# A change to a kernel

A Trainium2 kernel in Tile. Each change is traced through the code before it is run; then its result is given, and at the end why.

## The inputs

From the reference program:

~~~python
kernel_name = 'mk_xattn_seq_d1_seqx_r4_c4c494'
~~~

The reference program's inputs, by name, type and shape:

~~~text
x: float32 [32, 128, 512]
ctx_2048: float32 [32, 128, 512]
L0_xattn_ln1_w: float32 [512]
L0_xattn_ln1_b: float32 [512]
L0_xattn_ln2_w: float32 [512]
L0_xattn_ln2_b: float32 [512]
L0_xattn_maa_x: float32 [512]
L0_xattn_maa_w1: float32 [512, 160]
L0_xattn_maa_w2: float32 [5, 32, 512]
L0_xattn_maa_stack: float32 [5, 512]
L0_xattn_time_decay: float32 [512]
L0_xattn_decay_w1: float32 [512, 64]
L0_xattn_decay_w2: float32 [64, 512]
L0_xattn_faaaa: float32 [32, 16]
L0_xattn_Wr: float32 [512, 512]
L0_xattn_Wk: float32 [512, 512]
L0_xattn_Wv: float32 [512, 512]
L0_xattn_Wg: float32 [512, 512]
L0_xattn_Wo: float32 [512, 512]
L0_xattn_gn_w: float32 [512]
L0_xattn_gn_b: float32 [512]
L0_xattn_ffn_maa_k: float32 [512]
L0_xattn_ffn_maa_r: float32 [512]
L0_xattn_ffn_Wk: float32 [512, 512]
L0_xattn_ffn_Wr: float32 [512, 512]
L0_xattn_ffn_Wv: float32 [512, 512]
~~~

## The kernel

This version passes the check below. Parts that the changes do not touch are left out, as marked.

~~~python
from contextlib import ExitStack
import concourse.bass as bass
import concourse.tile as tile
from concourse import mybir
from concourse.masks import make_identity
from concourse._compat import with_exitstack
F32 = mybir.dt.float32
I32 = mybir.dt.int32
AF = mybir.ActivationFunctionType
ALU = mybir.AluOpType
AX = mybir.AxisListType
P = 128
B, L, E = 32, 128, 512
H, S = 32, 16
NE = E // P
HE = P // S
GB = 4
NG = B // GB
N = GB * L
T2 = L // 2
DH = 8
NDH = S // DH
NU = NDH * (S + 1)
XM = 32
XD = 64
EPS = 1e-5
V_LN1W, V_LN1B, V_LN2W, V_LN2B, V_MAAX, V_MAA, V_TD, V_GNW, V_GNB, V_FK, V_FR = (
    0, 1, 2, 3, 4, 5, 10, 11, 12, 13, 14)
NV = 15
PE, DVE, ACT, POOL, SP = range(5)
PASS = 0.43
GAP = 0.034
PE_GAP = 0.04
PAIR = 2.45 * PASS
WINDOW, KEEP, WAKE = 3.41, 0.4, 0.7
LANDING = 2.0
HOP = (0.2, 0.05, 0.05, 0.04, 0.08)
EPSILON = 0.0397
DUE = {"rec": (-0.0, 1.1), "mix": (-1.199, -0.678), "proj": (-1.193, 1.513), "gate": (1.096, 1.348), "prep": (0.06, 0.276), "back": (1.128, 2.553), "last1": (-13.962, -9.529), "last2": (6.538, 25.524)}
class Buf:
    def __init__(self, t):
        self.t, self.written, self.last, self.open = t, {}, {}, True
    def __getitem__(self, i):
        return self.t[i]
class Op:
    def __init__(self, eng, us, r=(), w=(), alloc=(), need=None, port=False, end=(), xfer=0.0):
        self.eng, self.us, self.r, self.w, self.alloc = eng, us, r, w, alloc
        self.need, self.port, self.end, self.xfer = need, port, end, xfer
class Plan:
    def __init__(self, tags):
        self.tags = tags
        self.slots = {t: [None] * n for t, (_, n) in tags.items()}
        self.free = [0.0] * 5
        self.queue = [0.0] * 5
        self.port = 0.0
        self.window, self.busy, self.warm = 0.0, 0.0, False
        self.streams = []
    def add(self, gen, v0, v1, steps):
        st = [gen, None, 0, v0, (v1 - v0) / steps]
        self.streams.append(st)
        self.advance(st, None)
    def advance(self, st, bufs):
        try:
            st[1] = st[0].send(bufs)
            st[2] += 1
        except StopIteration:
            self.streams.remove(st)
    def start(self, op):
        if op.need is not None and not op.need():
            return None
        t = self.free[op.eng]
        if op.port:
            t = max(t, self.port)
        after = lambda when: max((x if e == op.eng else x + HOP[e] for e, x in when), default=0.0)
        for b, part in op.r:
            t = max(t, after(b.written.values() if part is None else [b.written.get(part, b.written.get(None, (0, 0.0)))]))
        for b, part in op.w:
            if isinstance(b, Buf):
                t = max(t, after(b.last.items() if part is None else [b.written.get(part, (0, 0.0))]))
        for n, tag in enumerate(op.alloc):
            i = self.slot(tag, op.alloc[:n].count(tag))
            if i is None:
# ... lines 83 to 86 left out
    def slot(self, tag, n=0):
        b = self.slots[tag]
        free = [i for i in range(len(b)) if b[i] is None or not b[i].open]
        free.sort(key=lambda i: max(b[i].last.values(), default=0.0) if b[i] else 0.0)
        return free[n] if len(free) > n else None
    def matmul_time(self, t, us):
        while t >= self.window + WINDOW:
            self.warm = self.busy > (KEEP if self.warm else WAKE) * WINDOW
            self.window += WINDOW
            self.busy = max(0.0, self.busy - WINDOW) if self.busy > WINDOW else 0.0
        us = (us if self.warm else 2 * us) + PE_GAP
        self.busy += us
        return us
    def run(self):
        while self.streams:
# ... lines 102 to 110 left out
            for tag in op.alloc:
                i = self.slot(tag)
                b = self.slots[tag][i] = Buf(self.tags[tag][0]())
                new.append(b)
            us = op.us
            if us and op.eng == PE:
                us = self.matmul_time(t, us)
            elif us and op.eng != SP:
                us += GAP
            end = t + us
            self.free[op.eng] = end
            if op.port:
                self.port = end
            eng = op.eng
            if op.xfer:
                self.queue[eng] = max(self.queue[eng], end) + op.xfer
                eng, end = SP, self.queue[eng] + LANDING
            for b, _ in op.r:
                b.last[eng] = max(b.last.get(eng, 0.0), end)
            for b, part in op.w:
                b = b if isinstance(b, Buf) else new[b]
                b.written[part] = max(b.written.get(part, (0, 0.0)), (eng, end), key=lambda x: x[1])
                b.last[eng] = max(b.last.get(eng, 0.0), end)
            for b in op.end:
                (b if isinstance(b, Buf) else new[b]).open = False
            self.due = st[3] + st[4] * st[2]
            self.advance(st, new)
    def pick(self, best):
        t0 = min(t for t, _ in best)
        return min((x for x in best if x[0] <= t0 + EPSILON), key=lambda x: x[1][3] + x[1][4] * x[1][2])
@with_exitstack
def rwkv6_block(ctx: ExitStack, tc: tile.TileContext, x, prev, s0, vecs, u, maa_w1, maa_w2,
                decay_w1, decay_w2, wr, wk, wv, wg, wo, fk, fr, fv, out):
    nc = tc.nc
    ctx.enter_context(tc.manual_schedule())
    const = ctx.enter_context(tc.tile_pool(name="const", bufs=1))
    big = ctx.enter_context(tc.tile_pool(name="big", bufs=1))
    ps = ctx.enter_context(tc.tile_pool(name="ps", bufs=1, space=bass.MemoryType.PSUM))
    dram = ctx.enter_context(tc.tile_pool(name="dram", bufs=1, space=bass.MemoryType.DRAM))
    count = [0]
    def tag(pool, shape, name, bufs):
        def make():
            count[0] += 1
            return pool.tile(shape, F32, tag=name, bufs=bufs, name=f"{name}_{count[0]}")
        return make, bufs
    spec = [
        (big, [P, GB, E], "x", 2), (big, [P, NE, E], "wt", 3),
        (big, [P, NE * GB, L + 1], "xnT", 1), (big, [P, NE, N], "sx", 1),
        (big, [P, NE, N], "mx", 3), (big, [P, NE, N], "ev", 1), (big, [P, N], "blk", 4),
        (big, [P, S, L], "w", 1), (big, [P, S, L], "r", 2), (big, [P, S, L], "k", 2), (big, [P, S, L], "v", 2),
        (big, [P, GB * H, S], "y", 1),
        (big, [P, S, T2], "w01", 1), (big, [P, S, S], "st", 2), (big, [P, L], "rk", 2), (big, [P, T2], "a10", 2),
        (big, [P, DH, L], "am", 1), (big, [P, DH, T2], "a", 2), (big, [P, DH, L], "rm", 2),
        (big, [P, 2, N], "tha", 1), (big, [P, N], "th", 2),
        (big, [P, GB, 6], "stats", 2), (big, [P, GB, 2], "mv", 2), (big, [P, GB], "rstd", 2), (big, [P, GB], "nb", 2),
        (dram, [P, N], "dgate", 4 * NE), (dram, [P, NE, E], "dwv", 1),
        (ps, [P, N], "ps", 4), (ps, [P, DH, T2], "sc", 2), (ps, [P, DH, P], "acc", 1),
    ]
    plan = Plan({name: tag(pool, shape, name, bufs) for pool, shape, name, bufs in spec})
    vec = const.tile([P, NV, NE], F32, name="vec")
    pv = const.tile([P, 2, NE, B], F32, name="pv")
    ffn = const.tile([P, 3, NE], F32, name="ffn")
    u_sb = const.tile([P, S], F32, name="u_sb")
    w1_sb = const.tile([P, NE, 7 * XM], F32, name="w1_sb")
    w2p = const.tile([P, 5, E // 2], F32, name="w2p")
    dw1_sb = const.tile([P, NE, 2, XD], F32, name="dw1_sb")
    dw2p = const.tile([P, E // 2], F32, name="dw2p")
    thb = Buf(const.tile([P, N], F32, name="thb"))
    ident = const.tile([P, P], F32, name="ident")
    mhalf = const.tile([P, GB], F32, name="mhalf")
    by_head = const.tile([P, P], F32, name="by_head")
    make_identity(nc, ident)
    nc.gpsimd.tensor_copy(by_head.rearrange("p (b e h) -> p b e h", b=GB, e=NE),
                          ident.rearrange("p (b h e) -> p b e h", b=GB, e=NE))
    nc.gpsimd.memset(mhalf, -0.5)
    nc.gpsimd.memset(thb.t, 0.0)
    nc.gpsimd.memset(w1_sb[:, :, 5 * XM : 6 * XM], 0.0)
    nc.vector.memset(w2p, 0.0)
    def constants():
        nc.sync.dma_start(out=vec, in_=vecs)
        nc.gpsimd.tensor_scalar(ffn[:, 0, :], vec[:, V_FK, :], -1.0, 1.0, ALU.mult, ALU.add)
        nc.gpsimd.tensor_scalar(ffn[:, 2, :], vec[:, V_FR, :], -1.0, 1.0, ALU.mult, ALU.add)
        nc.gpsimd.tensor_tensor(ffn[:, 1, :], ffn[:, 0, :], vec[:, V_LN2B, :], ALU.mult)
        nc.gpsimd.tensor_tensor(ffn[:, 0, :], ffn[:, 0, :], vec[:, V_LN2W, :], ALU.mult)
        nc.sync.dma_start(out=pv, in_=prev)
        halves = lambda w, h: w.rearrange("r (f h p) -> h r f p", h=2, p=P)[h]
        nc.sync.dma_start(out=w1_sb[:, :, 0 : 5 * XM], in_=maa_w1.rearrange("(c p) o -> p c o", p=P))
        for m in (1, 0, 2, 3, 4):
            for h, queue in enumerate((nc.sync, nc.scalar)):
                r = h * XD + (XM if m in (1, 3) else 0)
                queue.dma_start(out=w2p[r : r + XM, m, :].rearrange("r (f p) -> r f p", p=P),
                                in_=halves(maa_w2[m * XM : (m + 1) * XM, :], h))
            if m == 1:
                nc.sync.dma_start(out=dw1_sb[:, :, 0, :], in_=decay_w1.rearrange("(c p) o -> p c o", p=P))
                for h, queue in enumerate((nc.sync, nc.scalar)):
                    queue.dma_start(out=dw2p[h * XD : (h + 1) * XD, :].rearrange("r (f p) -> r f p", p=P),
                                    in_=halves(decay_w2, h))
        for e in range(NE):
            nc.sync.dma_start(out=lanes(u_sb, e), in_=u[e * HE : (e + 1) * HE, :].unsqueeze(0).to_broadcast([GB, HE, S]))
    def lanes(t, e):
        return t[e::NE]
    def col(v, e):
        return vec[:, v, e : e + 1]
    def bt(ap):
        return ap.rearrange("p (b t) -> p b t", t=L)
    def pair(ap):
        return ap.rearrange("p c (n j) -> p c n j", j=2)
    def load_x(g, need=None, bs=range(GB)):
        b0, b1 = bs[0], bs[-1] + 1
        (xt,) = yield Op(SP, 0.4, w=[(0, None)], alloc=["x"], xfer=part(4.5, bs), need=need)
        nc.sync.dma_start(out=xt[:, b0:b1, :], in_=x[g * GB + b0 : g * GB + b1].rearrange("b t e -> t b e"))
        return xt
    def weight(ap, need=None, after=()):
        (t,) = yield Op(SP, 0.4, r=[(b, None) for b in after], w=[(0, None)], alloc=["wt"], xfer=4.5, need=need)
        nc.sync.dma_start(out=t.t, in_=ap if after else ap.rearrange("(c p) o -> p c o", p=P))
        return t
    centered = []
    def center(w):
        wh = w.t.rearrange("p c (h d) -> p (c h) d", d=S)
        (am,) = yield Op(POOL, 2.4, r=[(w, None)], w=[(0, None)], alloc=["am"], port=True,
                         need=lambda: "xin" in data[0])
        t = am.t.rearrange("p d t -> p (d t)").rearrange("p (h d) -> p h d", d=S // 2)
        nc.gpsimd.tensor_tensor(t, wh[:, :, 0 : S // 2], wh[:, :, S // 2 : S], ALU.add)
        for n in (4, 2, 1):
            yield Op(POOL, 0.3 * n, w=[(am, None)], port=True)
            nc.gpsimd.tensor_tensor(t[:, :, 0:n], t[:, :, 0:n], t[:, :, n : 2 * n], ALU.add)
        yield Op(POOL, 0.4, w=[(am, None)], port=True)
        nc.gpsimd.tensor_scalar(t[:, :, 0:1], t[:, :, 0:1], -1.0 / S, None, ALU.mult)
        yield Op(POOL, 4.8, r=[(am, None)], w=[(w, None)], port=True, end=[am])
        nc.gpsimd.tensor_tensor(wh, wh, t[:, :, 0:1].to_broadcast([P, NE * H, S]), ALU.add)
        (dw,) = yield Op(SP, 0.4, r=[(w, None)], w=[(0, None)], alloc=["dwv"], xfer=4.5)
        nc.sync.dma_start(out=dw.t, in_=w.t)
        centered.append(dw)
    def part(us, bs):
        return us if len(bs) == GB else us * len(bs) / GB + 0.03
    def layernorm_T(g, src, sums, vw, vb, which, use, take, need=None, bs=range(GB)):
        b0, nb_ = bs[0], len(bs)
        bsl, cols = slice(b0, b0 + nb_), slice(b0 * L, (b0 + nb_) * L)
        if sums is None:
            xh = src
            stats, mv = yield Op(DVE, 0.88, r=[(src, b0)], w=[(0, b0), (1, b0)], alloc=["stats", "mv"])
            for b in bs:
                if b != b0:
                    yield Op(DVE, 0.88, r=[(src, b)], w=[(stats, b), (mv, b)])
                nc.vector.bn_stats(stats[:, b, :], src[:, b, :])
                nc.vector.bn_aggr(mv[:, b, :], stats[:, b, :])
            stats.open = False
            mean, var, scale = mv[:, bsl, 0], mv[:, bsl, 1], 1.0
        else:
            mv = sums
            yield Op(DVE, 0.16, r=[(mv, b) for b in bs], w=[(mv, "m")])
            mean, var, scale = mv[:, bsl, 0], mv[:, bsl, 1], 1.0 / E
            nc.vector.tensor_scalar(mean, mean, -1.0 / E, None, ALU.mult)
            xh = None
            for b in bs:
                if xh is None:
                    (xh,) = yield Op(ACT, 0.83, r=[(src, b), (mv, "m")], w=[(0, b), (mv, ("v", b))], alloc=["ev"])
                else:
                    yield Op(ACT, 0.83, r=[(src, b), (mv, "m")], w=[(xh, b), (mv, ("v", b))])
                nc.scalar.activation(xh[:, b, :], src[:, b, :], AF.Square, bias=mv[:, b, 0:1],
                                     accum_out=mv[:, b, 1:2])
        (rstd,) = yield Op(DVE, 0.16, r=[(mv, None)], w=[(0, None)], alloc=["rstd"], port=True)
        nc.vector.tensor_scalar(rstd[:, bsl], var, scale, EPS, ALU.mult, ALU.add)
        yield Op(POOL, 1.1, r=[(rstd, None)], w=[(rstd, None)], port=True)
        nc.gpsimd.tensor_tensor(rstd[:, bsl], rstd[:, bsl], mhalf[:, bsl], ALU.pow)
        (nb,) = yield Op(DVE, 0.16, r=[(mv, None), (rstd, None)], w=[(0, None)], alloc=["nb"], port=True, end=[mv])
        nc.vector.scalar_tensor_tensor(nb[:, bsl], mean, -1.0 if sums is None else 1.0, rstd[:, bsl], ALU.mult, ALU.mult)
        for b in bs:
            yield Op(ACT, 0.8, r=[(src, b), (nb, None), (rstd, None)], w=[(xh, b)])
            nc.scalar.activation(xh[:, b, :], src[:, b, :], AF.Identity, bias=nb[:, b : b + 1],
                                 scale=rstd[:, b : b + 1])
        rstd.open = nb.open = False
        (xnT,) = yield Op(ACT, 0.25, w=[(0, "p")], alloc=["xnT"], need=need)
        nc.scalar.copy(xnT[:, :, 0].rearrange("p (e b) -> p e b", b=GB)[:, :, bsl],
                       pv[:, 1 - which, :, g * GB + b0 : g * GB + b0 + nb_])
        late = []
        def evict(e, pt):
            yield Op(ACT, part(0.78, bs), r=[(pt, None)], w=[(xnT, e)])
            nc.scalar.activation(xnT[:, e * GB + b0 : e * GB + b0 + nb_, 1 : L + 1], bt(pt[:, cols]), AF.Identity,
                                 bias=col(vb, e), scale=col(vw, e))
            yield from use(xnT, e, pt, tiles)
        for e in range(NE):
            if e == 0:
                pt, *tiles = yield Op(PE, 0.11 * nb_, r=[(xh, None)], w=[(0, None)], alloc=["ps", *take])
            else:
                (pt,) = yield Op(PE, 0.11 * nb_, r=[(xh, None)], w=[(0, None)], alloc=["ps"])
            for b in bs:
                nc.tensor.transpose(pt[:, b * L : (b + 1) * L], xh[:, b, e * P : (e + 1) * P], ident)
            late.append((e, pt))
            if len(late) > 1:
                yield from evict(*late.pop(0))
        xh.open = False
        yield from evict(*late.pop(0))
        return (xnT, *tiles)
    def row(xnT, e, shift, bs=range(GB)):
        return xnT[:, e * GB + bs[0] : e * GB + bs[-1] + 1, shift : shift + L]
    def matmuls(p, w, xin, e, cols=slice(0, N)):
        for c in range(NE):
            nc.tensor.matmul(p, lhsT=w[:, c, e * P : (e + 1) * P], rhs=xin[:, c, cols], start=(c == 0), stop=(c == NE - 1))
    def side_by_side(pp, w, up, low):
        for p, h, t in zip(pp, (slice(0, XD), slice(XD, P)), (up, low)):
            nc.tensor.matmul(p.t, lhsT=w[h, :], rhs=t[h, :], start=True, stop=True)
    def to_lanes(d, name, src, e):
        for eng, queue, bs, end in ((SP, nc.sync, (0, 1), []), (ACT, nc.scalar, (2, 3), [src])):
            if name not in d:
                (d[name],) = yield Op(eng, 1.32, r=[(src, None)], w=[(0, (e, eng))], alloc=[name], xfer=1.2, end=end)
            else:
                yield Op(eng, 1.32, r=[(src, None)], w=[(d[name], (e, eng))], xfer=1.2, end=end)
            for b in bs:
                queue.dma_start(out=lanes(d[name].t[b * H : (b + 1) * H], e), in_=src[:, b * L : (b + 1) * L])
    def front_mix(g, d):
        xt = yield from load_x(g, (lambda: "x1" in data[g - 3]) if g > 2 else (lambda: "xin" in data[0]) if g else None)
        if g == 0:
            constants()
        need = (lambda: "ln2" in data[g - 3]) if g > 2 else None
        def use(xnT, e, pt, tiles):
            yield Op(ACT, 0.75, w=[(pt, None)])
            nc.scalar.activation(pt.t, pt.t, AF.Identity, bias=col(V_LN1B, e), scale=col(V_LN1W, e))
            sx, xin = tiles
            yield Op(DVE, 0.69, r=[(xnT, e), (xnT, "p"), (pt, None)], w=[(sx, e)])
            nc.vector.tensor_tensor(bt(sx[:, e, :]), row(xnT, e, 0), bt(pt.t), ALU.subtract)
            yield Op(DVE, 0.75, r=[(pt, None), (sx, e)], w=[(xin, e)], end=[pt])
            nc.vector.scalar_tensor_tensor(xin[:, e, :], sx[:, e, :], col(V_MAAX, e), pt.t, ALU.mult, ALU.add)
        xnT, sx, xin = yield from layernorm_T(g, xt, None, V_LN1W, V_LN1B, 0, use, ("sx", "mx"), need)
        d["xin"] = True
        if g == 0:
            yield Op(POOL, 0.9)
            nc.gpsimd.tensor_copy(w1_sb[:, :, 6 * XM : 7 * XM], w1_sb[:, :, 4 * XM : 5 * XM])
            nc.gpsimd.tensor_copy(dw1_sb[:, :, 1, :], dw1_sb[:, :, 0, :])
        (pm,) = yield Op(PE, 8 * PASS, r=[(xin, None)], w=[(0, None)], alloc=["ps"])
        for c in range(NE):
            nc.tensor.matmul(pm.t, lhsT=w1_sb[:, c, 0 : 4 * XM], rhs=xin[:, c, :], start=(c == 0), stop=(c == NE - 1))
        (pm2,) = yield Op(PE, 8 * PASS, r=[(xin, None)], w=[(0, None)], alloc=["ps"], end=[xin])
        for c in range(NE):
            nc.tensor.matmul(pm2[0 : 3 * XM, :], lhsT=w1_sb[:, c, 4 * XM : 7 * XM], rhs=xin[:, c, :],
                             start=(c == 0), stop=(c == NE - 1))
        (tha,) = yield Op(ACT, 0.6, r=[(pm, None)], w=[(0, 0)], alloc=["tha"])
        nc.scalar.activation(tha[:, 0, :], pm.t, AF.Tanh)
        yield Op(ACT, 0.6, r=[(pm, None)], w=[(tha, 1)])
        nc.scalar.activation(tha[0:XD, 1, :], pm[XD:P, :], AF.Tanh)
        yield Op(ACT, 0.6, r=[(pm, None)], w=[(tha, 2)], end=[pm])
        nc.scalar.activation(tha[XD:P, 1, :], pm[0:XD, :], AF.Tanh)
        yield Op(ACT, 0.6, r=[(pm2, None)], w=[(thb, None)], end=[pm2],
                 need=(lambda: "mixed" in data[g - 1]) if g else None)
        nc.scalar.activation(thb[0 : 3 * XM, :], pm2[0 : 3 * XM, :], AF.Tanh)
        done = [0, 0]
        def mixed(m, i, pp, x5):
            for f, p in zip((2 * i, 2 * i + 1), pp):
                yield Op(DVE, 0.75, r=[(p, None), (sx, None)], w=[(p, None)])
                nc.vector.scalar_tensor_tensor(p.t, p.t, col(V_MAA + m, f), sx[:, f, :], ALU.add, ALU.mult)
                yield Op(DVE, 0.69, r=[(p, None), (xnT, None)], w=[(x5, f)], end=[p])
                nc.vector.tensor_tensor(bt(x5[:, f, :]), bt(p.t), xnT[:, f * GB : (f + 1) * GB, 1 : L + 1], ALU.add)
                done[1] += 1
            if i == 1:
                d["x5", m] = x5
        for m in (1, 0, 3, 2, 4) if g else (1, 0, 2, 3, 4):
            up, low = (thb.t, thb.t) if m == 4 else (tha[:, 0, :], tha[:, 1, :]) if m < 2 else (tha[:, 1, :], tha[:, 0, :])
            for i in range(2):
                pp = yield Op(PE, PAIR, r=[(thb, None), (tha, None)], w=[(0, None), (1, None)],
                              alloc=["ps", "ps"] + ([] if i else ["mx"]), need=lambda: done[1] >= done[0] - 1)
                if i == 0:
                    x5 = pp.pop()
                side_by_side(pp, w2p[:, m, i * P : (i + 1) * P], up, low)
                done[0] += 2
                plan.add(mixed(m, i, pp, x5), plan.due, plan.due + 0.02, 4)
        yield Op(PE, 0.0, need=lambda: done[1] == 5 * NE)
        xnT.open = sx.open = tha.open = False
        d["mixed"] = True
    def front_proj(g, d):
        has = lambda m: (lambda: ("x5", m) in d)
        free = lambda: ("front", "weights") in data[g - 1]
        ws = {}
        if g == 0:
            ws[2] = yield from weight(wv)
            plan.add(center(ws[2]), -1.0, -0.9, 8)
            ws[0] = yield from weight(wk)
            ws[3] = yield from weight(wr)
        yield Op(PE, 0.0, need=has(1))
        x5 = d["x5", 1]
        (pd,) = yield Op(PE, 8 * PASS, r=[(x5, None)], w=[(0, None)], alloc=["ps"], end=[x5])
        for c in range(NE):
            nc.tensor.matmul(pd.t, lhsT=dw1_sb[:, c, :, :].rearrange("p h o -> p (h o)"), rhs=x5[:, c, :],
                             start=(c == 0), stop=(c == NE - 1))
        (dlo,) = yield Op(ACT, 0.6, r=[(pd, None)], w=[(0, None)], alloc=["blk"], end=[pd])
        nc.scalar.activation(dlo.t, pd.t, AF.Tanh)
        for i in range(2):
            pp = yield Op(PE, PAIR, r=[(dlo, None)], w=[(0, None), (1, None)], alloc=["ps", "ps"], end=[dlo] if i else [])
            side_by_side(pp, dw2p[:, i * P : (i + 1) * P], dlo.t, dlo.t)
            for f, p in zip((2 * i, 2 * i + 1), pp):
                (ev,) = yield Op(ACT, 0.69, r=[(p, None)], w=[(0, None)], alloc=["blk"], end=[p])
                nc.scalar.activation(ev.t, p.t, AF.Exp, bias=col(V_TD, f))
                yield Op(ACT, 0.6, w=[(ev, None)])
                nc.scalar.activation(ev.t, ev.t, AF.Exp, scale=-1.0)
                yield from to_lanes(d, "w", ev, f)
        if g:
            ws[0] = yield from weight(wk, free)
        order = ((0, "k", 3, wr), (3, "r", 2, wv), (2, "v", 4, wg))
        if g == 0:
            order = ((0, "k", 2, wv), (2, "v", 3, wr), (3, "r", 4, wg))
        for m, name, nxt, wap in order:
            w = ws[m]
            if nxt not in ws:
                ws[nxt] = yield from (weight(centered[0].t, None, centered) if nxt == 2 else weight(wap))
            yield Op(PE, 0.0, need=lambda: ("x5", m) in d and (m != 2 or centered))
            x5 = d["x5", m]
            late = []
            for e in range(NE + 1):
                if e < NE:
                    (p,) = yield Op(PE, 8 * PASS, r=[(x5, None), (w, None)], w=[(0, None)], alloc=["ps"])
                    matmuls(p.t, w, x5, e)
                    late.append(p)
                    if e == NE - 1:
                        x5.open = w.open = False
                if e > 0:
                    p, f = late.pop(0), e - 1
                    (ev,) = yield Op(ACT, 0.6, r=[(p, None)], w=[(0, None)], alloc=["blk"], end=[p])
                    nc.scalar.copy(ev.t, p.t)
                    yield from to_lanes(d, name, ev, f)
# ... lines 429 to 431 left out
    def front_gate(g, d):
        yield Op(PE, 0.0, need=lambda: ("x5", 4) in d and "wg" in d)
        x5, w = d["x5", 4], d["wg"]
        late = []
        for e in range(NE + 1):
            if e < NE:
                (p,) = yield Op(PE, 8 * PASS, r=[(x5, None), (w, None)], w=[(0, None)], alloc=["ps"])
                matmuls(p.t, w, x5, e)
                late.append(p)
                if e == NE - 1:
                    x5.open = w.open = False
            if e > 0:
                p, f = late.pop(0), e - 1
                (th,) = yield Op(ACT, 0.6, r=[(p, None)], w=[(0, None)], alloc=["blk"])
                nc.scalar.activation(th.t, p.t, AF.Tanh, scale=0.5)
                yield Op(DVE, 0.69, r=[(p, None)], w=[(th, None)], end=[p])
                nc.vector.scalar_tensor_tensor(th.t, th.t, 1.0, p.t, ALU.add, ALU.mult)
                (d["gate", f],) = yield Op(SP, 0.4, r=[(th, None)], w=[(0, None)], alloc=["dgate"], xfer=1.3, end=[th])
                nc.sync.dma_start(out=d["gate", f].t, in_=th.t)
    def prep(g, d):
        (st,) = yield Op(SP, 1.6, w=[(0, None)], alloc=["st"], xfer=1.5,
                         need=(lambda: "w01" in data[g - 1]) if g else None)
        s0g = s0[g * P : (g + 1) * P, :].rearrange("(b e h) k -> e b h k", e=NE, h=HE)
        for e in range(NE):
            nc.sync.dma_start(out=lanes(st.t, e).rearrange("p k d -> p (k d)"), in_=s0g[e])
        if g == 0:
            yield Op(DVE, 0.0, need=lambda: ("k", "all") in d)
            k, w = d["k"], d["w"]
            yield from states(d, st)
            k2, w2 = pair(k.t), pair(w.t)
            (kn,) = yield Op(DVE, 1.2, r=[(k, None), (w, None)], w=[(0, 0)], alloc=["k"], port=True)
            nc.vector.tensor_tensor(pair(kn.t)[:, :, :, 0], k2[:, :, :, 0], w2[:, :, :, 1], ALU.mult)
            yield Op(ACT, 1.1, r=[(k, None)], w=[(kn, 1)])
# ... lines 465 to 468 left out
            r2 = pair(r.t)
            (rn,) = yield Op(DVE, 1.2, r=[(r, None), (w, None)], w=[(0, 1)], alloc=["r"], port=True, end=[w])
            nc.vector.tensor_tensor(pair(rn.t)[:, :, :, 1], r2[:, :, :, 1], w2[:, :, :, 0], ALU.mult)
            yield Op(ACT, 1.1, r=[(r, None)], w=[(rn, 0)])
# ... lines 473 to 476 left out
        yield Op(DVE, 0.0, need=lambda: ("r", "all") in d)
# ... lines 478 to 480 left out
        yield from states(d, st)
        yield Op(DVE, 1.2, r=[(w, None)], w=[(k, None)], port=True)
        nc.vector.tensor_tensor(k2[:, :, :, 0], k2[:, :, :, 0], w2[:, :, :, 1], ALU.mult)
        yield Op(DVE, 1.2, r=[(w, None)], w=[(r, None)], port=True)
        nc.vector.tensor_tensor(r2[:, :, :, 1], r2[:, :, :, 1], w2[:, :, :, 0], ALU.mult)
        w01 = yield from pair_decays(w, [w])
        d.update(st=st, w01=w01)
    def states(d, st):
        (t,) = yield Op(DVE, 0.5, r=[(st, None)], w=[(0, None)], alloc=["stats"], port=True)
        sm = t.t.rearrange("p b s -> p (b s)")[:, 0:S]
        nc.vector.tensor_reduce(sm, st.t, AX.X, ALU.add)
        nc.vector.tensor_scalar(sm, sm, -1.0 / S, None, ALU.mult)
        yield Op(DVE, 0.35, r=[(t, None)], w=[(st, None)], port=True, end=[t])
        nc.vector.tensor_tensor(st.t, st.t, sm.unsqueeze(2).to_broadcast([P, S, S]), ALU.add)
    def pair_decays(w, end):
        w2 = pair(w.t)
        (w01,) = yield Op(DVE, 1.73, r=[(w, None)], w=[(0, None)], alloc=["w01"], port=True, end=end)
        nc.vector.memset(w01[:, :, 0:1], 0.0)
        nc.vector.tensor_tensor(w01[:, :, 1:T2], w2[:, :, 0 : T2 - 1, 0], w2[:, :, 0 : T2 - 1, 1], ALU.mult)
        return w01
    def bonus(d, k, r):
        k2, r2 = pair(k.t), pair(r.t)
        rk = None
        for q0 in range(0, S, NE):
            (qq,) = yield Op(DVE, 0.68, r=[(r, None), (k, None)], w=[(0, None)], alloc=["ps"], port=True)
            qv = qq.t.rearrange("p (q t) -> p q t", t=L)
            nc.vector.tensor_tensor(qv, r[:, q0 : q0 + NE, :], k[:, q0 : q0 + NE, :], ALU.mult)
# ... lines 508 to 516 left out
        for q0 in (0, S // 2):
            (pp,) = yield Op(DVE, 0.68, r=[(r, None), (k, None)], w=[(0, None)], alloc=["blk"], port=True)
            pv_ = pp.t.rearrange("p (q n) -> p q n", n=T2)
            nc.vector.tensor_tensor(pv_, r2[:, q0 : q0 + S // 2, :, 1], k2[:, q0 : q0 + S // 2, :, 0], ALU.mult)
            if a10 is None:
                (a10,) = yield Op(DVE, 1.01, r=[(pp, None)], w=[(0, None)], alloc=["a10"], end=[pp])
                nc.vector.tensor_reduce(a10.t, pv_.rearrange("p q n -> p n q"), AX.X, ALU.add)
            else:
                (t,) = yield Op(DVE, 1.2, r=[(pp, None)], w=[(a10, None), (0, None)], alloc=["ps"], end=[pp, 0])
                nc.vector.tensor_reduce(t[:, 0:T2], pv_.rearrange("p q n -> p n q"), AX.X, ALU.add)
                nc.vector.tensor_tensor(a10.t, a10.t, t[:, 0:T2], ALU.add)
        d.update(rk=rk, a10=a10)
    def first_bonus(d, k, r):
        yield from bonus(d, k, r)
        k.open = r.open = False
    def units():
        for g in range(NG):
            for dh in range(NDH):
                for q in range(S + 1):
                    yield g, dh, q
    unit = {}
    def rec_act(gs):
        for g in gs:
            d = data[g]
            yield Op(ACT, 0.0, need=lambda: "w01" in d and ("v", "all") in d)
            for dh in range(NDH):
                for q in range(S):
                    sc, = yield Op(ACT, 0.59, r=[(d["w01"], None)], w=[(0, None)], alloc=["sc"])
                    nc.scalar.copy(sc.t, d["w01"][:, q : q + 1, :].to_broadcast([P, DH, T2]))
                    unit[g, dh, q, "sc"] = sc
            d["w01"].open = False
    def rec_state(gs):
        for g in gs:
            d = data[g]
            yield Op(ACT, 0.0, need=lambda: "w01" in d and ("v", "all") in d)
            for dh in range(NDH):
                for q in range(S):
                    a, = yield Op(ACT, 0.21, r=[(d["st"], None)], w=[(0, 0)], alloc=["a"])
                    nc.scalar.copy(a[:, :, 0], d["st"][:, q, dh * DH : (dh + 1) * DH])
                    unit[g, dh, q, "a"] = a
            d["st"].open = False
    def rec_pool(gs):
        for g in gs:
            d = data[g]
            yield Op(POOL, 0.0, need=lambda: "w01" in d and ("v", "all") in d)
            k, v = d["k"], d["v"]
            for dh in range(NDH):
                ds = slice(dh * DH, (dh + 1) * DH)
                for q in range(S):
                    (am,) = yield Op(POOL, 2.39, r=[(k, None), (v, None)], w=[(0, None)], alloc=["am"], port=True)
                    nc.gpsimd.tensor_tensor(am.t, v[:, ds, :], k[:, q : q + 1, :].to_broadcast([P, DH, L]), ALU.mult)
                    yield Op(POOL, 0.0, need=lambda: (g, dh, q, "a") in unit)
                    a, am2 = unit[g, dh, q, "a"], pair(am.t)
                    yield Op(POOL, 1.03, r=[(am, None)], w=[(a, 1)], port=True, end=[am])
                    nc.gpsimd.tensor_tensor(a[:, :, 1:T2], am2[:, :, 0 : T2 - 1, 0], am2[:, :, 0 : T2 - 1, 1], ALU.add)
                    unit[g, dh, q, "sum"] = True
            k.open = False
    def rec_dve(gs):
        for g in gs:
            d = data[g]
            yield Op(DVE, 0.0, need=lambda: "w01" in d and ("v", "all") in d)
            r, v = d["r"], d["v"]
            r2, v2 = pair(r.t), pair(v.t)
            for dh in range(NDH):
                ds = slice(dh * DH, (dh + 1) * DH)
                for q in range(S):
                    yield Op(DVE, 0.0, need=lambda: (g, dh, q, "sum") in unit and (g, dh, q, "sc") in unit)
                    a, sc = unit[g, dh, q, "a"], unit[g, dh, q, "sc"]
                    yield Op(DVE, 1.22, r=[(a, None)], w=[(sc, None)], end=[a])
# ... lines 586 to 593 left out
                yield Op(DVE, 0.0, need=lambda: "a10" in d)
                (rm,) = yield Op(DVE, 1.2, r=[(v, None), (d["rk"], None)], w=[(0, None)], alloc=["rm"], port=True)
                nc.vector.tensor_tensor(rm.t, v[:, ds, :], d["rk"].t.unsqueeze(1).to_broadcast([P, DH, L]), ALU.mult)
                (am,) = yield Op(DVE, 0.67, r=[(v, None), (d["a10"], None)], w=[(0, None)], alloc=["ps"], port=True)
                bo = am.t.rearrange("p (d n) -> p d n", n=T2)
                nc.vector.tensor_tensor(bo, v2[:, ds, :, 0], d["a10"].t.unsqueeze(1).to_broadcast([P, DH, T2]),
# ... lines 600 to 605 left out
    def rec_pe(gs):
        for g in gs:
            d = data[g]
            for dh in range(NDH):
                acc = None
                for q in range(S + 1):
                    yield Op(PE, 0.0, need=lambda: (g, dh, q, "rm") in unit)
                    rm = unit[g, dh, q, "rm"]
                    if acc is None:
                        (acc,) = yield Op(PE, 0.875, r=[(rm, None)], w=[(0, None)], alloc=["acc"], end=[rm])
                    else:
                        yield Op(PE, 0.875, r=[(rm, None)], w=[(acc, None)], end=[rm])
                    for i in range(DH):
                        nc.tensor.matmul(acc[:, i, :], lhsT=rm[:, i, :], rhs=by_head, is_transpose=True,
                                         start=(q == 0 and i % 4 == 0), stop=(q == S), skip_group_check=True)
                unit[g, dh, "acc"] = acc
    def rec_out(gs):
        for g in gs:
            d = data[g]
            for dh in range(NDH):
                yield Op(ACT, 0.0, need=lambda: (g, dh, "acc") in unit)
                acc = unit[g, dh, "acc"]
                if dh == 0:
                    (d["y"],) = yield Op(ACT, 1.9, r=[(acc, None)], w=[(0, dh)], alloc=["y"], end=[acc])
                else:
                    yield Op(ACT, 1.9, r=[(acc, None)], w=[(d["y"], dh)], end=[acc])
                nc.scalar.copy(d["y"].t.rearrange("p l d -> p d l")[:, dh * DH : (dh + 1) * DH, :], acc.t)
            d["rec"] = True
    def last_weights(W):
        for name, ap in (("wo", wo), ("fk", fk), ("fr", fr)):
            W[name] = yield from weight(ap, lambda: ("back", "weights") in data[NG - 2])
        W["fv"] = yield from weight(fv, lambda: ("wo", "used") in W)
    def back(g, d, bs=range(GB), W=None):
        b0, b1 = bs[0], bs[-1] + 1
        cols, half = slice(b0 * L, b1 * L), len(bs) < GB
        def get(name, ap, need=None):
            if W is None:
                return (yield from weight(ap, need))
            yield Op(PE, 0.0, need=lambda: name in W)
            return W[name]
        yield Op(DVE, 0.0, need=lambda: "rec" in d and ("gate", NE - 1) in d)
# ... lines 647 to 656 left out
        yield Op(DVE, part(0.69, bs), w=[(small, None)], port=True)
# ... lines 658 to 665 left out
        yield Op(DVE, part(2.4, bs), r=[(small, None)], w=[(y, ("n", b0))], port=True, end=[small])
# ... lines 667 to 692 left out
        sums, late = None, []
# ... lines 694 to 713 left out
        need = (lambda: "mixed" in data[g + 2]) if g + 2 < NG else None
        def use(xnT, e, pt, tiles):
            yield Op(ACT, part(0.75, bs), w=[(pt, None)])
            nc.scalar.activation(pt[:, cols], pt[:, cols], AF.Identity, bias=ffn[:, 1, e : e + 1], scale=ffn[:, 0, e : e + 1])
            (xk,) = tiles
            yield Op(DVE, part(0.75, bs), r=[(xnT, e), (xnT, "p"), (pt, None)], w=[(xk, e)], end=[pt])
            nc.vector.scalar_tensor_tensor(bt(xk[:, e, cols]), row(xnT, e, 0, bs), col(V_FK, e), bt(pt[:, cols]),
                                           ALU.mult, ALU.add)
        def receptance(xnT):
            xr = None
            for e in range(NE):
                if xr is None:
                    pr, xr = yield Op(ACT, part(0.75, bs), r=[(xnT, e)], w=[(0, None)], alloc=["ps", "mx"])
                else:
                    (pr,) = yield Op(ACT, part(0.75, bs), r=[(xnT, e)], w=[(0, None)], alloc=["ps"])
                nc.scalar.activation(bt(pr[:, cols]), row(xnT, e, 1, bs), AF.Copy, scale=ffn[:, 2, e : e + 1])
                yield Op(DVE, part(0.75, bs), r=[(xnT, e), (pr, None)], w=[(xr, e)], end=[pr])
                nc.vector.scalar_tensor_tensor(bt(xr[:, e, cols]), row(xnT, e, 0, bs), col(V_FR, e), bt(pr[:, cols]),
                                               ALU.mult, ALU.add)
            return xr
        xnT, xk = yield from layernorm_T(g, x1, sums, V_LN2W, V_LN2B, 1, use, ("mx",), need, bs)
# ... lines 735 to 798 left out
    W = {}
# ... lines 800 to 804 left out
def kernel(**inputs):
# ... lines 806 to 810 left out
    tiles = lambda v: v.reshape(v.shape[:-1] + (NE, P))
# ... lines 812 to 829 left out
    args = [nc.dram_tensor(n, v.shape, mybir.dt.from_np(v.dtype), kind="ExternalInput").ap()
            for n, v in arrays.items()]
    args.append(nc.dram_tensor("out_0", (B, L, E), F32, kind="ExternalOutput").ap())
# ... lines 833 to 837 left out
~~~

## The check

Each version is built for the chip and then run in the instruction-level simulator with its race detector on. The run must end, and the outputs must be finite and agree with the reference within bounds. A version can fail by a data race, a semaphore race, a deadlock, NaN or inf, wrong values, a read of memory that it has not written, or a refusal by the build. The simulator fills memory that was never written with NaN and refuses most reads of bytes that still belong to an earlier tile. Tile gives a tile its slot at its first write; tiles of one tag take their slots in the order in which the code first writes them, while other ready work may be reordered; a deadlock over slots is found when the kernel is built.

## Change 1, to the kernel above

~~~diff
--- before.py
+++ after.py
@@ -35,6 +35,7 @@
 WINDOW, KEEP, WAKE = 3.41, 0.4, 0.7
 LANDING = 2.0
 HOP = (0.2, 0.05, 0.05, 0.04, 0.08)
+ON_POOL = (2, 3, 4)
 EPSILON = 0.0397
 DUE = {"rec": (-0.0, 1.1), "mix": (-1.199, -0.678), "proj": (-1.193, 1.513), "gate": (1.096, 1.348), "prep": (0.06, 0.276), "back": (1.128, 2.553), "last1": (-13.962, -9.529), "last2": (6.538, 25.524)}
 class Buf:
@@ -171,11 +172,12 @@
     pv = const.tile([P, 2, NE, B], F32, name="pv")
     ffn = const.tile([P, 3, NE], F32, name="ffn")
     u_sb = const.tile([P, S], F32, name="u_sb")
-    w1_sb = const.tile([P, NE, 7 * XM], F32, name="w1_sb")
-    w2p = const.tile([P, 5, E // 2], F32, name="w2p")
-    dw1_sb = const.tile([P, NE, 2, XD], F32, name="dw1_sb")
-    dw2p = const.tile([P, E // 2], F32, name="dw2p")
-    thb = Buf(const.tile([P, N], F32, name="thb"))
+    w1_sb = const.tile([P, NE, 5 * XM], F32, name="w1_sb")
+    w2p = const.tile([P, 4, E // 2], F32, name="w2p")
+    w2b = const.tile([P, E], F32, name="w2b")
+    dw1_sb = const.tile([P, NE, XD], F32, name="dw1_sb")
+    dw2p = const.tile([P, E], F32, name="dw2p")
+    thb = Buf(const.tile([P, N // 2], F32, name="thb"))
     ident = const.tile([P, P], F32, name="ident")
     mhalf = const.tile([P, GB], F32, name="mhalf")
     by_head = const.tile([P, P], F32, name="by_head")
@@ -184,8 +186,8 @@
                           ident.rearrange("p (b h e) -> p b e h", b=GB, e=NE))
     nc.gpsimd.memset(mhalf, -0.5)
     nc.gpsimd.memset(thb.t, 0.0)
-    nc.gpsimd.memset(w1_sb[:, :, 5 * XM : 6 * XM], 0.0)
     nc.vector.memset(w2p, 0.0)
+    nc.vector.memset(w2b, 0.0)
     def constants():
         nc.sync.dma_start(out=vec, in_=vecs)
         nc.gpsimd.tensor_scalar(ffn[:, 0, :], vec[:, V_FK, :], -1.0, 1.0, ALU.mult, ALU.add)
@@ -194,17 +196,18 @@
         nc.gpsimd.tensor_tensor(ffn[:, 0, :], ffn[:, 0, :], vec[:, V_LN2W, :], ALU.mult)
         nc.sync.dma_start(out=pv, in_=prev)
         halves = lambda w, h: w.rearrange("r (f h p) -> h r f p", h=2, p=P)[h]
-        nc.sync.dma_start(out=w1_sb[:, :, 0 : 5 * XM], in_=maa_w1.rearrange("(c p) o -> p c o", p=P))
-        for m in (1, 0, 2, 3, 4):
+        nc.sync.dma_start(out=w1_sb, in_=maa_w1.rearrange("(c p) o -> p c o", p=P))
+        for m in (1, 0, 2, 3):
             for h, queue in enumerate((nc.sync, nc.scalar)):
                 r = h * XD + (XM if m in (1, 3) else 0)
                 queue.dma_start(out=w2p[r : r + XM, m, :].rearrange("r (f p) -> r f p", p=P),
                                 in_=halves(maa_w2[m * XM : (m + 1) * XM, :], h))
             if m == 1:
-                nc.sync.dma_start(out=dw1_sb[:, :, 0, :], in_=decay_w1.rearrange("(c p) o -> p c o", p=P))
+                nc.sync.dma_start(out=dw1_sb, in_=decay_w1.rearrange("(c p) o -> p c o", p=P))
                 for h, queue in enumerate((nc.sync, nc.scalar)):
-                    queue.dma_start(out=dw2p[h * XD : (h + 1) * XD, :].rearrange("r (f p) -> r f p", p=P),
-                                    in_=halves(decay_w2, h))
+                    queue.dma_start(out=dw2p[h * XD : (h + 1) * XD, :], in_=decay_w2)
+        for h, queue in enumerate((nc.sync, nc.scalar)):
+            queue.dma_start(out=w2b[h * XD : h * XD + XM, :], in_=maa_w2[4 * XM : 5 * XM, :])
         for e in range(NE):
             nc.sync.dma_start(out=lanes(u_sb, e), in_=u[e * HE : (e + 1) * HE, :].unsqueeze(0).to_broadcast([GB, HE, S]))
     def lanes(t, e):
@@ -307,6 +310,18 @@
     def matmuls(p, w, xin, e, cols=slice(0, N)):
         for c in range(NE):
             nc.tensor.matmul(p, lhsT=w[:, c, e * P : (e + 1) * P], rhs=xin[:, c, cols], start=(c == 0), stop=(c == NE - 1))
+    def first_split(p, w, rows, xin):
+        for c in range(NE):
+            for h in range(2):
+                nc.tensor.matmul(p[h * XD : h * XD + rows, 0 : N // 2], lhsT=w[:, c, :],
+                                 rhs=xin[:, c, h * N // 2 : (h + 1) * N // 2], start=(c == 0), stop=(c == NE - 1))
+    def second_split(pp, w, i, t):
+        for j in range(2):
+            for h in range(2):
+                f = (j + h) % 2
+                nc.tensor.matmul(pp[f][:, h * N // 2 : (h + 1) * N // 2],
+                                 lhsT=w[h * XD : (h + 1) * XD, (2 * i + f) * P : (2 * i + f + 1) * P],
+                                 rhs=t[h * XD : (h + 1) * XD, :], start=True, stop=True)
     def side_by_side(pp, w, up, low):
         for p, h, t in zip(pp, (slice(0, XD), slice(XD, P)), (up, low)):
             nc.tensor.matmul(p.t, lhsT=w[h, :], rhs=t[h, :], start=True, stop=True)
@@ -321,6 +336,8 @@
     def front_mix(g, d):
         xt = yield from load_x(g, (lambda: "x1" in data[g - 3]) if g > 2 else (lambda: "xin" in data[0]) if g else None)
         if g == 0:
+            yield Op(SP, 5.5, xfer=4.0)
+            yield Op(ACT, 3.9)
             constants()
         need = (lambda: "ln2" in data[g - 3]) if g > 2 else None
         def use(xnT, e, pt, tiles):
@@ -333,44 +350,48 @@
             nc.vector.scalar_tensor_tensor(xin[:, e, :], sx[:, e, :], col(V_MAAX, e), pt.t, ALU.mult, ALU.add)
         xnT, sx, xin = yield from layernorm_T(g, xt, None, V_LN1W, V_LN1B, 0, use, ("sx", "mx"), need)
         d["xin"] = True
-        if g == 0:
-            yield Op(POOL, 0.9)
-            nc.gpsimd.tensor_copy(w1_sb[:, :, 6 * XM : 7 * XM], w1_sb[:, :, 4 * XM : 5 * XM])
-            nc.gpsimd.tensor_copy(dw1_sb[:, :, 1, :], dw1_sb[:, :, 0, :])
         (pm,) = yield Op(PE, 8 * PASS, r=[(xin, None)], w=[(0, None)], alloc=["ps"])
         for c in range(NE):
             nc.tensor.matmul(pm.t, lhsT=w1_sb[:, c, 0 : 4 * XM], rhs=xin[:, c, :], start=(c == 0), stop=(c == NE - 1))
-        (pm2,) = yield Op(PE, 8 * PASS, r=[(xin, None)], w=[(0, None)], alloc=["ps"], end=[xin])
-        for c in range(NE):
-            nc.tensor.matmul(pm2[0 : 3 * XM, :], lhsT=w1_sb[:, c, 4 * XM : 7 * XM], rhs=xin[:, c, :],
-                             start=(c == 0), stop=(c == NE - 1))
+        (pm2,) = yield Op(PE, 2 * PAIR, r=[(xin, None)], w=[(0, None)], alloc=["ps"], end=[xin])
+        first_split(pm2, w1_sb[:, :, 4 * XM : 5 * XM], XM, xin)
         (tha,) = yield Op(ACT, 0.6, r=[(pm, None)], w=[(0, 0)], alloc=["tha"])
         nc.scalar.activation(tha[:, 0, :], pm.t, AF.Tanh)
         yield Op(ACT, 0.6, r=[(pm, None)], w=[(tha, 1)])
         nc.scalar.activation(tha[0:XD, 1, :], pm[XD:P, :], AF.Tanh)
         yield Op(ACT, 0.6, r=[(pm, None)], w=[(tha, 2)], end=[pm])
         nc.scalar.activation(tha[XD:P, 1, :], pm[0:XD, :], AF.Tanh)
-        yield Op(ACT, 0.6, r=[(pm2, None)], w=[(thb, None)], end=[pm2],
+        yield Op(ACT, 0.8, r=[(pm2, None)], w=[(thb, None)], end=[pm2],
                  need=(lambda: "mixed" in data[g - 1]) if g else None)
-        nc.scalar.activation(thb[0 : 3 * XM, :], pm2[0 : 3 * XM, :], AF.Tanh)
+        for h in (0, XD):
+            nc.scalar.activation(thb[h : h + XM, :], pm2[h : h + XM, 0 : N // 2], AF.Tanh)
         done = [0, 0]
         def mixed(m, i, pp, x5):
             for f, p in zip((2 * i, 2 * i + 1), pp):
-                yield Op(DVE, 0.75, r=[(p, None), (sx, None)], w=[(p, None)])
-                nc.vector.scalar_tensor_tensor(p.t, p.t, col(V_MAA + m, f), sx[:, f, :], ALU.add, ALU.mult)
-                yield Op(DVE, 0.69, r=[(p, None), (xnT, None)], w=[(x5, f)], end=[p])
-                nc.vector.tensor_tensor(bt(x5[:, f, :]), bt(p.t), xnT[:, f * GB : (f + 1) * GB, 1 : L + 1], ALU.add)
+                if g and m in ON_POOL:
+                    yield Op(DVE, 0.75, r=[(p, None), (sx, None)], w=[(x5, f)], end=[p])
+                    nc.vector.scalar_tensor_tensor(x5[:, f, :], p.t, col(V_MAA + m, f), sx[:, f, :], ALU.add, ALU.mult)
+                    yield Op(POOL, 1.08, r=[(xnT, None)], w=[(x5, f)], port=True)
+                    nc.gpsimd.tensor_tensor(bt(x5[:, f, :]), bt(x5[:, f, :]), row(xnT, f, 1), ALU.add)
+                else:
+                    yield Op(DVE, 0.75, r=[(p, None), (sx, None)], w=[(p, None)])
+                    nc.vector.scalar_tensor_tensor(p.t, p.t, col(V_MAA + m, f), sx[:, f, :], ALU.add, ALU.mult)
+                    yield Op(DVE, 0.69, r=[(p, None), (xnT, None)], w=[(x5, f)], end=[p])
+                    nc.vector.tensor_tensor(bt(x5[:, f, :]), bt(p.t), row(xnT, f, 1), ALU.add)
                 done[1] += 1
             if i == 1:
                 d["x5", m] = x5
         for m in (1, 0, 3, 2, 4) if g else (1, 0, 2, 3, 4):
-            up, low = (thb.t, thb.t) if m == 4 else (tha[:, 0, :], tha[:, 1, :]) if m < 2 else (tha[:, 1, :], tha[:, 0, :])
+            up, low = (tha[:, 0, :], tha[:, 1, :]) if m < 2 else (tha[:, 1, :], tha[:, 0, :])
             for i in range(2):
                 pp = yield Op(PE, PAIR, r=[(thb, None), (tha, None)], w=[(0, None), (1, None)],
                               alloc=["ps", "ps"] + ([] if i else ["mx"]), need=lambda: done[1] >= done[0] - 1)
                 if i == 0:
                     x5 = pp.pop()
-                side_by_side(pp, w2p[:, m, i * P : (i + 1) * P], up, low)
+                if m == 4:
+                    second_split(pp, w2b, i, thb.t)
+                else:
+                    side_by_side(pp, w2p[:, m, i * P : (i + 1) * P], up, low)
                 done[0] += 2
                 plan.add(mixed(m, i, pp, x5), plan.due, plan.due + 0.02, 4)
         yield Op(PE, 0.0, need=lambda: done[1] == 5 * NE)
@@ -387,15 +408,13 @@
             ws[3] = yield from weight(wr)
         yield Op(PE, 0.0, need=has(1))
         x5 = d["x5", 1]
-        (pd,) = yield Op(PE, 8 * PASS, r=[(x5, None)], w=[(0, None)], alloc=["ps"], end=[x5])
-        for c in range(NE):
-            nc.tensor.matmul(pd.t, lhsT=dw1_sb[:, c, :, :].rearrange("p h o -> p (h o)"), rhs=x5[:, c, :],
-                             start=(c == 0), stop=(c == NE - 1))
-        (dlo,) = yield Op(ACT, 0.6, r=[(pd, None)], w=[(0, None)], alloc=["blk"], end=[pd])
-        nc.scalar.activation(dlo.t, pd.t, AF.Tanh)
+        (pd,) = yield Op(PE, 2 * PAIR, r=[(x5, None)], w=[(0, None)], alloc=["ps"], end=[x5])
+        first_split(pd, dw1_sb, XD, x5)
+        (dlo,) = yield Op(ACT, 0.38, r=[(pd, None)], w=[(0, None)], alloc=["blk"], end=[pd])
+        nc.scalar.activation(dlo[:, 0 : N // 2], pd[:, 0 : N // 2], AF.Tanh)
         for i in range(2):
             pp = yield Op(PE, PAIR, r=[(dlo, None)], w=[(0, None), (1, None)], alloc=["ps", "ps"], end=[dlo] if i else [])
-            side_by_side(pp, dw2p[:, i * P : (i + 1) * P], dlo.t, dlo.t)
+            second_split(pp, dw2p, i, dlo[:, 0 : N // 2])
             for f, p in zip((2 * i, 2 * i + 1), pp):
                 (ev,) = yield Op(ACT, 0.69, r=[(p, None)], w=[(0, None)], alloc=["blk"], end=[p])
                 nc.scalar.activation(ev.t, p.t, AF.Exp, bias=col(V_TD, f))
~~~

### Trace

1. Hunks in order.
- `ON_POOL = (2, 3, 4)`: new constant.
- Const tiles: `w1_sb` 7·XM to 5·XM columns, `w2p` 4 slices, new `w2b` [128,512], `dw1_sb` [128,4,64], `dw2p` [128,512], `thb` [128,256].
- The `w1_sb` memset goes; a `w2b` memset comes.
- `constants`: new loads for `w1_sb`, `dw1_sb`, `dw2p`, `w2b`; m=4 leaves the `w2p` loop.
- New `first_split`, `second_split`: matmuls into "ps" tiles.
- Two planner-only Ops for g=0.
- `front_mix`: Pool copies removed; `pm2`, `thb` split in halves; GpSimd add in `mixed`; m=4 through `second_split`.
- `front_proj`: `pd`, `dlo`, `pp` through the split helpers.
Partly left out: back, bonus, front_proj, kernel, prep, rec_dve, run, rwkv6_block, start; none of it is guessed.

2. SBUF space per partition. `w1_sb` 3584 to 2560 B (-1024), `w2p` 5120 to 4096 (-1024), `w2b` +2048, `dw1_sb` 2048 to 1024 (-1024), `dw2p` 1024 to 2048 (+1024), `thb` 2048 to 1024 (-1024). Net -1024 B, so the total shrinks.

3. Loads. `w1_sb` [128,4,160] takes all of `maa_w1`, as the old slice did. The old `halves(decay_w2, h)` filled 64 rows by 256 columns, so `decay_w2` is [64,512]; it now lands whole on rows 0:64 and again on 64:128 of `dw2p`. `w2b` gets `maa_w2[128:160]` on rows 0:32 and 64:96; rows 32:64 and 96:128 keep the memset zero. Is anything left unwritten by the removed Pool copies? They filled `w1_sb` columns 192:224 and `dw1_sb[:, :, 1]`, which no longer exist. `constants()` is still traced before `first_split`, so each load precedes its first reader.

4. `first_split` for `pm2`, rows=32. Order: (c0,h0) start, (c0,h1) start, (c1,h0), (c1,h1), ... (c3,h1) stop. h=0 writes partitions 0:32, columns 0:256, from `xin[:, c, 0:256]`; h=1 writes partitions 64:96, columns 0:256, from `xin[:, c, 256:512]` (`h * N // 2` gives 0 and 256). Both groups are open in one 2 KiB bank. Does the start of (c0,h1) clear the bits of group h=0? The Trainium skill, "PSUM — Partial Sum Buffer", states that a first matmul clears its bank only on the quadrants it writes, and that groups in different quadrants of one bank are independent. h=0 sits in quadrant 0, h=1 in quadrant 2. Both contract over all 128 rows, so they differ by column tile, which may share a bank. Accumulation holds.

5. `first_split` for `pd`, rows=64: h=0 writes partitions 0:64 (quadrants 0, 1), h=1 writes 64:128 (quadrants 2, 3). The zero regions are disjoint again. `lhsT=dw1_sb[:, c, :]` is [128,64], matching 64 output partitions, and output starts 0 and 64 are legal column positions.

6. Readers of these tiles. The Tanh reads `pm2[0:32, 0:256]` and `pm2[64:96, 0:256]`, exactly the written blocks. `thb` rows 32:64 and 96:128 stay at the memset zero, so the K=64 products meet zero times zero there, never NaN. `dlo[:, 0:256]` reads `pd[:, 0:256]`, all 128 partitions written; `second_split` receives only `dlo[:, 0 : N // 2]`, so the unwritten half of the "blk" tile is never read.

7. `second_split` values. With i=0:
- j0,h0: f=0, `pp[0][:, 0:256]`, rows 0:64, weight columns 0:128.
- j0,h1: f=1, `pp[1][:, 256:512]`, rows 64:128, columns 128:256.
- j1,h0: f=1, `pp[1][:, 0:256]`, rows 0:64, columns 128:256.
- j1,h1: f=0, `pp[0][:, 256:512]`, rows 64:128, columns 0:128.
With i=1 the columns are 256:384 and 384:512. Tile `pp[f]` holds feature block 2i+f for all 512 tokens, as `zip((2 * i, 2 * i + 1), pp)` expects. Each matmul has `start=True, stop=True`; a start clears bits and keeps data, so the first half survives the second. The arithmetic is right.

8. `second_split` banks. `lhsT` and `rhs` start at partition 0 for h=0 and at 64 for h=1, with K=64: two different row tiles. The second matmul (rows 64:128) and the third (rows 0:64) are neighbours on TensorE and both write `pp[1]`, one bank, all four quadrants. The first and fourth share `pp[0]` across row tiles as well. Can the second and third overlap? The Trainium skill, "TensorE: Matmul & The Clock Gate", states that matmuls on distinct row groups run concurrently, starting a few ns apart, in program order of start and end only. The third needs rows 0:64 free, so it can start once the first ends, while the second, begun slightly later, is still writing `pp[1]`. The PSUM page cited in step 4 states that different row tiles may not access one bank at once, that software must synchronise them, and that disjoint columns do not help.

9. Does any line order them? The four matmuls follow one `yield Op(PE, PAIR, ...)` with nothing between. They write disjoint columns, so no data dependency joins them, and Tile gives two TensorE instructions queue order only, which does not cover row tiles in one bank. The old `side_by_side` gave each row tile its own PSUM tile through `zip(pp, (slice(0, XD), slice(XD, P)), ...)`; the new helper drops that separation. This is an unordered PSUM bank conflict, present in every call: twice per group in `front_proj`, twice per group for m=4.

10. `mixed` on Pool, g≥1, m in 2, 3, 4. VectorE reads `p` as its single PSUM input and writes `x5[:, f, :]`; GpSimd adds `row(xnT, f, 1)`, which expands to `xnT[:, f*4 : f*4+4, 1:129]`, the old slice. Both GpSimd operands are SBUF, and each core stays on its own partitions. `done[1] += 1` follows the emission of the add, and `d["x5", m]` is set after i=1's last add. Could i=0's stream lag? `need=lambda: done[1] >= done[0] - 1` admits i=1 with one block of i=0 pending, and consumers of `x5` need two further blocks, on engines where i=0's op is due earlier; the lag closes in practice, though `run` is partly left out.

11. Slot lifetimes. `p` now ends at the VectorE op, freeing "ps" earlier; `xnT.open` is cleared only after `done[1] == 5 * NE`, which covers the Pool reads. The allocation lists are unchanged, and the two planner Ops emit no instruction and take no slot. No new slot cycle appears.

12. Weighing. Shapes, zero regions, written ranges and values hold in steps 2 to 7, 10 and 11. The fault is the cross-row-tile write into one bank in `second_split`, structural on every schedule. It is first met at g=0, most likely in `front_proj` once `("x5", 1)` exists, otherwise at m=4. The alternating `f = (j + h) % 2` separates only matmuls 1/2 and 3/4, not 2/3. The forecast is a PSUM bank conflict, with some chance that the build inserts a wait or refuses the pattern instead.

Verdict before the run: it fails with a data race (chance of passing: 40 in 100).

### Result

The version failed with a data race.

~~~text
PsumBankConflict: PSUM bank conflict (core 0): PE WRITE(ps_44_293) and the earlier PE WRITE(ps_44_293) both use PSUM bank 0, partitions 0-31, and nothing orders them: the earlier instruction is PE instruction #46 and engine PE is only synchronized with PE instructions through #42. PSUM collision: two Tensor Engine matmuls from different row tiles (stationary operands at SBUF partitions 64 and 0, tiling mode 64x128) write the same PSUM bank quadrant (partitions 0-127 and 0-127) without ordering. The PE array runs different row tiles of one tiling mode concurrently; on trn2 this is NRT error 1004 (PSUM_COLLISION) at 4 or more fp32 columns per matmul and silently wrong sums at 1-2 columns.
Prior Instruction I-295 :  PE Matmult out=[dt.float32@ps_44_293_set+256:[[512, 128], [1, 256]]] in=[dt.float32@blk_41_286_set+32768:[[512, 64], [1, 256]], dt.float32@dw2p_76_set+32896:[[512, 64], [1, 128]]] start_tensor_calc=True stop_tensor_calc=True tile_size=(64, 128) tile_position=(64, 0) 
Current Instruction I-296 :  PE Matmult out=[dt.float32@ps_44_293_set:[[512, 128], [1, 256]]] in=[dt.float32@blk_41_286_set:[[512, 64], [1, 256]], dt.float32@dw2p_76_set+128:[[512, 64], [1, 128]]] start_tensor_calc=True stop_tensor_calc=True tile_size=(64, 128) tile_position=(0, 0) 
~~~

## Trying a fix

Steps 8 and 9 found this: I-295 is the second matmul of `second_split` in `front_proj`, tile position (64, 0), and I-296 the third, at (0, 0). Both write `ps_44_293`, columns 256:512 and 0:256. The repair needs one PSUM tile per row tile.

~~~diff
--- before.py
+++ after.py
@@ -317,8 +317,7 @@
                                  rhs=xin[:, c, h * N // 2 : (h + 1) * N // 2], start=(c == 0), stop=(c == NE - 1))
     def second_split(pp, w, i, t):
-        for j in range(2):
+        for f in range(2):
             for h in range(2):
-                f = (j + h) % 2
-                nc.tensor.matmul(pp[f][:, h * N // 2 : (h + 1) * N // 2],
+                nc.tensor.matmul(pp[h][:, f * N // 2 : (f + 1) * N // 2],
                                  lhsT=w[h * XD : (h + 1) * XD, (2 * i + f) * P : (2 * i + f + 1) * P],
                                  rhs=t[h * XD : (h + 1) * XD, :], start=True, stop=True)
@@ -326,12 +325,16 @@
         for p, h, t in zip(pp, (slice(0, XD), slice(XD, P)), (up, low)):
             nc.tensor.matmul(p.t, lhsT=w[h, :], rhs=t[h, :], start=True, stop=True)
-    def to_lanes(d, name, src, e):
-        for eng, queue, bs, end in ((SP, nc.sync, (0, 1), []), (ACT, nc.scalar, (2, 3), [src])):
+    def to_lanes(d, name, src, e, split=False):
+        for n, (eng, queue, bs, end) in enumerate(((SP, nc.sync, (0, 1), []), (ACT, nc.scalar, (2, 3), [src]))):
             if name not in d:
                 (d[name],) = yield Op(eng, 1.32, r=[(src, None)], w=[(0, (e, eng))], alloc=[name], xfer=1.2, end=end)
             else:
                 yield Op(eng, 1.32, r=[(src, None)], w=[(d[name], (e, eng))], xfer=1.2, end=end)
-            for b in bs:
-                queue.dma_start(out=lanes(d[name].t[b * H : (b + 1) * H], e), in_=src[:, b * L : (b + 1) * L])
+            if split:
+                moves = [(e - e % 2 + n, 2 * (e % 2) + b, 2 * n + b) for b in range(2)]
+            else:
+                moves = [(e, b, b) for b in bs]
+            for f, b, s in moves:
+                queue.dma_start(out=lanes(d[name].t[b * H : (b + 1) * H], f), in_=src[:, s * L : (s + 1) * L])
     def front_mix(g, d):
         xt = yield from load_x(g, (lambda: "x1" in data[g - 3]) if g > 2 else (lambda: "xin" in data[0]) if g else None)
@@ -368,15 +371,27 @@
         done = [0, 0]
         def mixed(m, i, pp, x5):
-            for f, p in zip((2 * i, 2 * i + 1), pp):
+            for n, p in enumerate(pp):
+                key = 2 * i + n
+                if m == 4:
+                    pieces = [(2 * i + j, slice(j * N // 2, (j + 1) * N // 2), slice(n * N // 2, (n + 1) * N // 2),
+                               range(2 * n, 2 * n + 2)) for j in range(2)]
+                else:
+                    pieces = [(key, slice(0, N), slice(0, N), range(GB))]
                 if g and m in ON_POOL:
-                    yield Op(DVE, 0.75, r=[(p, None), (sx, None)], w=[(x5, f)], end=[p])
-                    nc.vector.scalar_tensor_tensor(x5[:, f, :], p.t, col(V_MAA + m, f), sx[:, f, :], ALU.add, ALU.mult)
-                    yield Op(POOL, 1.08, r=[(xnT, None)], w=[(x5, f)], port=True)
-                    nc.gpsimd.tensor_tensor(bt(x5[:, f, :]), bt(x5[:, f, :]), row(xnT, f, 1), ALU.add)
+                    yield Op(DVE, 0.75, r=[(p, None), (sx, None)], w=[(x5, key)], end=[p])
+                    for f, s, o, bs in pieces:
+                        nc.vector.scalar_tensor_tensor(x5[:, f, o], p[:, s], col(V_MAA + m, f), sx[:, f, o],
+                                                       ALU.add, ALU.mult)
+                    yield Op(POOL, 1.08, r=[(xnT, None)], w=[(x5, key)], port=True)
+                    for f, s, o, bs in pieces:
+                        nc.gpsimd.tensor_tensor(bt(x5[:, f, o]), bt(x5[:, f, o]), row(xnT, f, 1, bs), ALU.add)
                 else:
                     yield Op(DVE, 0.75, r=[(p, None), (sx, None)], w=[(p, None)])
-                    nc.vector.scalar_tensor_tensor(p.t, p.t, col(V_MAA + m, f), sx[:, f, :], ALU.add, ALU.mult)
-                    yield Op(DVE, 0.69, r=[(p, None), (xnT, None)], w=[(x5, f)], end=[p])
-                    nc.vector.tensor_tensor(bt(x5[:, f, :]), bt(p.t), row(xnT, f, 1), ALU.add)
+                    for f, s, o, bs in pieces:
+                        nc.vector.scalar_tensor_tensor(p[:, s], p[:, s], col(V_MAA + m, f), sx[:, f, o],
+                                                       ALU.add, ALU.mult)
+                    yield Op(DVE, 0.69, r=[(p, None), (xnT, None)], w=[(x5, key)], end=[p])
+                    for f, s, o, bs in pieces:
+                        nc.vector.tensor_tensor(bt(x5[:, f, o]), bt(p[:, s]), row(xnT, f, 1, bs), ALU.add)
                 done[1] += 1
             if i == 1:
@@ -416,10 +431,12 @@
             pp = yield Op(PE, PAIR, r=[(dlo, None)], w=[(0, None), (1, None)], alloc=["ps", "ps"], end=[dlo] if i else [])
             second_split(pp, dw2p, i, dlo[:, 0 : N // 2])
-            for f, p in zip((2 * i, 2 * i + 1), pp):
+            for h, p in enumerate(pp):
                 (ev,) = yield Op(ACT, 0.69, r=[(p, None)], w=[(0, None)], alloc=["blk"], end=[p])
-                nc.scalar.activation(ev.t, p.t, AF.Exp, bias=col(V_TD, f))
+                for j in range(2):
+                    part_cols = slice(j * N // 2, (j + 1) * N // 2)
+                    nc.scalar.activation(ev[:, part_cols], p[:, part_cols], AF.Exp, bias=col(V_TD, 2 * i + j))
                 yield Op(ACT, 0.6, w=[(ev, None)])
                 nc.scalar.activation(ev.t, ev.t, AF.Exp, scale=-1.0)
-                yield from to_lanes(d, "w", ev, f)
+                yield from to_lanes(d, "w", ev, 2 * i + h, True)
         if g:
             ws[0] = yield from weight(wk, free)
~~~

Each `pp[h]` is now written only by row tile h, and both consumers follow the new layout: features side by side for one token half. Every `Op` keeps its slots and releases, so no new slot cycle should appear. The new risks are a wrong index in `pieces` or `moves`, and a fault in later groups that the early stop hid, such as the Pool adds. The indices recount correctly, so a pass is likely. Chance of passing: 85 in 100.

The patched version passed the check.

The patched version passed, so the check finds no conflict in either `second_split` call. The patch cures the fault and keeps both K=64 splits; the price is two half-width instructions in place of one at the `Exp` with bias and in `mixed` for m=4. No hunk was tested alone, and the patched version was not run on a chip. "The repair needs one PSUM tile per row tile" is too strict: ordering the two writes would also remove the conflict.

## Why change 1 failed

The rule comes from the Trainium skill, "PSUM — Partial Sum Buffer": different row tiles may not write one bank at once, and software must order them. Before the change `side_by_side` gave each row tile its own PSUM tile.

A chip would be harmed too: the same page reports error 1004 from 4 fp32 columns per matmul, and these write 256 (chip not run).

The trace in hindsight. Steps 8 and 9 decided it, and they hold. The result settles two doubts of step 12: the conflict is met first in `front_proj`, through `dw2p`, and the build neither refused the pattern nor added a wait. The m=4 call and the first/fourth pair in `pp[0]` were not reported; in the patched version neither shares a bank across row tiles. Step 10's "closes in practice" rested on the partly left out `run`. The patched version keeps `first_split` with both its calls and the `ON_POOL` add, in halves for m=4, so steps 4, 5 and 10 met no objection there, in the simulator only.

To carry over. When a change puts matmuls on different row tiles, such as K=64 halves starting at partitions 0 and 64, list for every matmul its row tile, its tiling mode and its PSUM bank and quadrants, and check that no bank quadrant is written by two row tiles of one tiling mode without a wait or an explicit drain between them. Disjoint columns in one bank and alternating the order of tiles do not separate them.
